# A change to a kernel

A Trainium2 kernel in Tile. Each change is traced through the code before it is run; then its result is given, and at the end why.

## The inputs

From the reference program:

~~~python
kernel_name = 'mk_adaln_ffn_d1_seqx_r4_cbbf86'
_drawn_inputs = setup_inputs
def setup_inputs(seed: int=0):
    np.random.seed(seed)
    _w = jnp.asarray
    def _rec_inputs():
        import jax
        import jax.numpy as jnp
        _rk = jax.random.key(seed)
        x = -7.109e-05 + 0.9999 * jax.random.normal(jax.random.fold_in(_rk, 1), (64, 64, 1024), jnp.float32)
        _lenS = 64 - jax.random.randint(jax.random.fold_in(_rk, 7), (64,), 0, max(1, 64 // 4) + 1, jnp.int32)
        _lenS2 = 64 - jax.random.randint(jax.random.fold_in(_rk, 8), (64,), 0, max(1, 64 // 4) + 1, jnp.int32)
        itok_B_0_15 = jax.random.randint(jax.random.fold_in(_rk, 11), (64,), 0, 16, jnp.int32)
        return (x, itok_B_0_15)
    x, itok_B_0_15 = _rec_inputs()
    def _L0_cond_setup():
        import jax, jax.numpy as jnp
        import numpy as np
        B, C, T = (64, 64, 1024)
        S, D = (16, 64)
        key = jax.random.key(seed)
        k1, k2, k3 = jax.random.split(key, 3)
        x = jax.random.normal(k1, (B, C, T), dtype=jnp.float32)
        condition = jax.random.randint(k2, (B,), 0, S, dtype=jnp.int64)
        bound = float(np.sqrt(6.0 / C))
        weights = jax.random.uniform(k3, (S, C, D), dtype=jnp.float32, minval=-bound, maxval=bound)
        return {'x': x, 'condition': condition, 'weights': weights}
    _L0_cond_all = _L0_cond_setup()
    _L0_cond_in = {k: v for k, v in _L0_cond_all.items() if k in ('weights',)}
    del _L0_cond_all
    def _L0_ffn_setup():
        import jax, jax.numpy as jnp
        import numpy as np
        NUM_EXPERTS = 4
        HIDDEN = 1024
        RANK = 8
        ALPHA = 8.0
        SCALE = ALPHA / RANK
        key = jax.random.key(seed)
        ks = jax.random.split(key, 6)
        B, T, H, E, R = (4, 1024, HIDDEN, NUM_EXPERTS, RANK)
        x = jax.random.normal(ks[0], (B, T, H), dtype=jnp.float32)
        W_up = jax.random.normal(ks[1], (H, H), dtype=jnp.float32) / np.sqrt(H)
        gate_w = jax.random.normal(ks[2], (E, H), dtype=jnp.float32) / np.sqrt(H)
        expert_bias = jnp.zeros((E,), dtype=jnp.float32)
        lora_A = jax.random.normal(ks[3], (E, R, H), dtype=jnp.float32) / np.sqrt(H)
        lora_B = jax.random.normal(ks[4], (E, H, R), dtype=jnp.float32) * 0.01
        return {'x': x, 'W_up': W_up, 'gate_w': gate_w, 'expert_bias': expert_bias, 'lora_A': lora_A, 'lora_B': lora_B}
    _L0_ffn_all = _L0_ffn_setup()
    _L0_ffn_in = {k: v for k, v in _L0_ffn_all.items() if k in ('W_up', 'gate_w', 'expert_bias', 'lora_A', 'lora_B')}
    del _L0_ffn_all
    return {'x': x, 'itok_B_0_15': itok_B_0_15, 'L0_cond_weights': _L0_cond_in['weights'], 'L0_ffn_W_up': _L0_ffn_in['W_up'], 'L0_ffn_gate_w': _L0_ffn_in['gate_w'], 'L0_ffn_expert_bias': _L0_ffn_in['expert_bias'], 'L0_ffn_lora_A': _L0_ffn_in['lora_A'], 'L0_ffn_lora_B': _L0_ffn_in['lora_B']}
def setup_inputs(seed=0):
    import zlib
    import numpy as np
    out = dict(_drawn_inputs(seed))
    spreads = {'L0_ffn_expert_bias': (0.0, 0.1)}
    factors = {}
    for name, (base, spread) in spreads.items():
        noise = np.random.default_rng([zlib.crc32(name.encode()), seed]).standard_normal(out[name].shape)
        drawn = base * np.exp(spread * noise) if base else spread * noise
        out[name] = jnp.asarray(drawn.astype(out[name].dtype))
    for name, factor in factors.items():
        out[name] = (out[name] * factor).astype(out[name].dtype)
    return out
~~~

## The kernel

This version passes the check below.

~~~python
from contextlib import ExitStack
import concourse.bass as bass
import concourse.tile as tile
from concourse import mybir
from concourse.masks import make_identity
from concourse._compat import with_exitstack
F32 = mybir.dt.float32
F32R = mybir.dt.float32r
BF16 = mybir.dt.bfloat16
I32 = mybir.dt.int32
ALU = mybir.AluOpType
AX = mybir.AxisListType
P = 128
KC = 8
E, R = 4, 8
ER = E * R
G = E + ER
WIDTHS = (354, 354, 352)
STARTS = (0, 354, 708)
NW = 1060
WARM = 32
GATE = (("lg", E), ("mx", 1), ("sc", E), ("m2", 1), ("zm", ER))
HALVES = (slice(0, 64), slice(64, 128))
BANKS = {"ups": 3, "dps": 2}
class InOrder:
    def __init__(self, tc, engine):
        self.tc, self.engine = tc, engine
    def __getattr__(self, name):
        fn = getattr(self.engine, name)
        return lambda *a, **k: self.tc.keep_in_program_order(fn(*a, **k))
@with_exitstack
def kernel_body(
    ctx: ExitStack,
    tc: tile.TileContext,
    x: bass.AP,
    xt: bass.AP,
    cond: bass.AP,
    cw: bass.AP,
    w: bass.AP,
    bias: bass.AP,
    lb: bass.AP,
    out: bass.AP,
):
    nc = tc.nc
    NP = x.shape[0]
    tensor, vector, scalar, pool = (
        InOrder(tc, e) for e in (nc.tensor, nc.vector, nc.scalar, nc.gpsimd)
    )
    cpool = ctx.enter_context(tc.tile_pool(name="const", bufs=1))
    stage = ctx.enter_context(tc.tile_pool(name="stage", bufs=6))
    xtp = ctx.enter_context(tc.tile_pool(name="xt", bufs=3))
    xsp = ctx.enter_context(tc.tile_pool(name="xsplit", bufs=3))
    xnp = ctx.enter_context(tc.tile_pool(name="xn", bufs=3))
    up = ctx.enter_context(tc.tile_pool(name="u", bufs=2))
    op = ctx.enter_context(tc.tile_pool(name="o", bufs=3))
    wsp = ctx.enter_context(tc.tile_pool(name="wsel", bufs=3))
    bdp = ctx.enter_context(tc.tile_pool(name="bd", bufs=3))
    sp = ctx.enter_context(tc.tile_pool(name="small", bufs=2))
    sidep = ctx.enter_context(tc.tile_pool(name="side", bufs=2))
    psum = ctx.enter_context(tc.tile_pool(name="ps", bufs=1, space=bass.MemoryType.PSUM))
    wh = [cpool.tile([P, KC, WIDTHS[j]], F32R, name=f"wh{j}") for j in range(3)]
    wl = [cpool.tile([P, KC, WIDTHS[j]], F32R, name=f"wl{j}") for j in range(3)]
    def split(hi, lo, src, engine=vector):
        scalar.copy(hi, src)
        engine.tensor_sub(lo, src, hi.bitcast(F32))
    ws, xts, xs, xns, ys, us, qs, zs, wsel, bd = ({} for _ in range(10))
    def load_x(i):
        t = xts[i] = xtp.tile([P, KC, P], F32, name="xt_sb")
        nc.sync.dma_start(t, xt[i])
    def split_x(i, k, engine=vector):
        if k.start == 0:
            xs[i] = [xsp.tile([P, KC, P], F32R, name=m) for m in ("xh", "xl")]
        h, lo = xs[i]
        split(h[:, k], lo[:, k], xts[i][:, k], engine)
    def load_xn(i):
        n = xnp.tile([P, KC * P], F32, name="xn")
        nc.sync.dma_start(n, x[i])
        xns[i] = n
    def load_w(j, k0, n=2):
        t = ws[j, k0] = stage.tile([P, 2, 354], F32, name="w_sb")[:, :n, : WIDTHS[j]]
        nc.sync.dma_start(t, w[j][:, k0 : k0 + n])
    def split_w(j, k0, n=2, engine=vector):
        split(wh[j][:, k0 : k0 + n], wl[j][:, k0 : k0 + n], ws.pop((j, k0)), engine)
    def main(pairs, j, hooks=(), names=("ups", "ups")):
        n = WIDTHS[j]
        ps = {i: psum.tile([P, 512], F32, name=m, bufs=BANKS[m]) for i, m in zip(pairs, names)}
        for k in range(KC):
            for i in pairs:
                h, lo = xs[i]
                o = ps[i][:, :n]
                tensor.matmul(o, h[:, k], wh[j][:, k], start=(k == 0), stop=False)
                tensor.matmul(o, h[:, k], wl[j][:, k], start=False, stop=False)
                tensor.matmul(o, lo[:, k], wh[j][:, k], start=False, stop=(k == KC - 1))
            for kk, fn in hooks:
                if kk == k:
                    fn()
        c = slice(STARTS[j], STARTS[j] + n)
        for i in pairs:
            if i == NP - 1 and j > 0:
                split(us[i][0][:, c], us[i][1][:, c], ps[i][:, :n])
                continue
            if j == 0:
                us[i] = [up.tile([P, NW], F32R, name=f"u{hf}") for hf in range(2)]
            for u, p in zip(us[i], HALVES):
                scalar.copy(u[p, c], ps[i][p, :n])
            for u, p, r in zip(us[i], HALVES, HALVES[::-1]):
                vector.tensor_sub(u[r, c], ps[i][p, :n], u[p, c].bitcast(F32))
    def load_cond(i):
        t = wsel[i] = wsp.tile([P, 2, 64], F32, name="wsel")
        for hf in range(2):
            pool.indirect_dma_start(
                out=t[:, hf],
                out_offset=None,
                in_=cw,
                in_offset=bass.IndirectOffsetOnAxis(ap=idx[:, 2 * i + hf : 2 * i + hf + 1], axis=0),
            )
    def split_cond(i):
        b = bd[i] = bdp.tile([P, 4, 64], F32R, name="bd")
        t = wsel.pop(i)
        split(b[:, 0:4:3], b[:, 1:3], t)
        if i == NP - 1:
            for hf, p in enumerate(HALVES):
                split(lastbd[p, 0, p], lastbd[p, 1, p], t[p, hf])
    def apply_cond(i, j):
        n = WIDTHS[j]
        c = slice(STARTS[j], STARTS[j] + n)
        s = slice(G if j == 0 else 0, n)
        d = slice(STARTS[j] + s.start - G, STARTS[j] + n - G)
        if j == 0:
            ys[i] = op.tile([P, KC * P], F32, name="y")
        side = sidep.tile([P, 354], F32, name="side")
        os_ = []
        for hf in range(2):
            o = psum.tile([P, 512], F32, name=f"o{hf}")
            b = bd[i][:, 2 * hf : 2 * hf + 2]
            tensor.matmul(o[:, :n], b, us[i][hf][:, c], start=True, stop=True)
            os_.append(o)
        o0, o1 = os_
        p0, p1 = HALVES
        scalar.copy(side[p0, :n], o0[p1, :n])
        vector.tensor_add(ys[i][p1, d], o1[p1, s], xns[i][p1, d])
        if j == 0:
            q = qs[i] = sp.tile([P, G], F32, name="q")
            vector.tensor_copy(q[p1], o1[p1, :G])
        scalar.copy(side[p1, :n], o1[p0, :n])
        vector.tensor_add(ys[i][p0, d], o0[p0, s], xns[i][p0, d])
        if j == 0:
            vector.tensor_copy(q[p0], o0[p0, :G])
            vector.tensor_add(q, q, side[:, :G])
        pool.tensor_add(ys[i][:, d], ys[i][:, d], side[:, s])
    def apply_whole(j):
        i, n = NP - 1, WIDTHS[j]
        h, lo = (u[:, STARTS[j] : STARTS[j] + n] for u in us[i])
        c = slice(STARTS[j] - G, STARTS[j] + n - G)
        o = psum.tile([P, 512], F32, name=f"o{j - 1}")[:, :n]
        tensor.matmul(o, lastbd[:, 0], h, start=True, stop=False)
        tensor.matmul(o, lastbd[:, 1], h, start=False, stop=False)
        tensor.matmul(o, lastbd[:, 0], lo, start=False, stop=True)
        vector.tensor_add(ys[i][:, c], o, xns[i][:, c])
        if j == 2:
            nc.sync.dma_start(out[i, :, c], ys[i][:, c])
    def gate(*pairs):
        t = {}
        for i in pairs:
            t[i] = {m: sp.tile([P, n], F32, name=m) for m, n in GATE}
            zs[i] = sp.tile([P, 3, ER], F32, name="z3")
        for i in pairs:
            vector.tensor_add(t[i]["lg"], qs[i][:, :E], bias_sb)
        for i in pairs:
            vector.reduce_max(t[i]["mx"], t[i]["lg"], AX.X)
        for i in pairs:
            vector.scalar_tensor_tensor(
                t[i]["sc"], t[i]["lg"], t[i]["mx"], rank, ALU.is_equal, ALU.mult
            )
        for i in pairs:
            vector.reduce_max(t[i]["m2"], t[i]["sc"], AX.X)
        for i in pairs:
            vector.scalar_tensor_tensor(
                t[i]["zm"].rearrange("p (e r) -> p e r", e=E),
                t[i]["sc"].unsqueeze(2).to_broadcast([P, E, R]),
                t[i]["m2"],
                qs.pop(i)[:, E:G].rearrange("p (e r) -> p e r", e=E),
                ALU.is_equal,
                ALU.mult,
            )
        for i in pairs:
            vector.tensor_copy(zs[i], t[i]["zm"].unsqueeze(1).to_broadcast([P, 3, ER]))
    def turn(i):
        zp = psum.tile([P, 512], F32, name="zps")
        tensor.transpose(zp[: 3 * ER, :P], zs[i].rearrange("p a b -> p (a b)"), ident)
        zt = zs[i] = sp.tile([3 * ER, P], F32R, name="zt", bufs=4)
        scalar.copy(zt, zp[: 3 * ER, :P])
        p = slice(2 * ER, 3 * ER)
        vector.tensor_sub(zt[p], zp[p, :P], zt[p].bitcast(F32))
    def delta(i, hf):
        o = psum.tile([P, 512], F32, name="dps", bufs=BANKS["dps"])
        d = slice(512 * hf, 512 * hf + 512)
        tensor.matmul(o, zs[i], b3[:, d], start=True, stop=True)
        y = ys[i]
        if i < NP - 1:
            vector.tensor_add(y[:, d], y[:, d], o)
            if hf == 1:
                nc.sync.dma_start(out[i], y)
            return
        n, m = xns[i], STARTS[2] - G - 512 * hf
        e = slice(d.start, d.start + min(m, 512))
        vector.tensor_add(y[:, e], y[:, e], o[:, : e.stop - e.start])
        if hf == 1:
            vector.tensor_add(n[:, e.stop :], n[:, e.stop :], o[:, m:])
            nc.sync.dma_start(out[i, :, : e.stop], y[:, : e.stop])
    warm = cpool.tile([P, P], BF16, name="warm")
    vector.memset(warm, 0.0)
    wps = psum.tile([P, 512], F32, name="zps")
    for a in range(WARM):
        tensor.matmul(wps[:, :128], warm, warm, start=True, stop=True)
    cond_sb = cpool.tile([P, 2 * NP], I32, name="cond_sb")
    x2 = cpool.tile([P, 2, KC, P], F32, name="x2")
    x2h = cpool.tile([P, 2, KC, P], F32R, name="x2h")
    x2l = cpool.tile([P, 2, KC, P], F32R, name="x2l")
    for k0, n in ((0, 1), (1, 1), (2, 2), (4, 2), (6, 2)):
        load_w(0, k0, n)
        split_w(0, k0, n)
        if k0 == 1:
            nc.sync.dma_start(cond_sb, cond.to_broadcast([P, 2 * NP]))
        k = slice(k0, k0 + n)
        nc.sync.dma_start(x2[:, :, k], xt[:2, :, k].rearrange("i p k r -> p i k r"))
        split(x2h[:, :, k], x2l[:, :, k], x2[:, :, k])
    for i in range(2):
        xs[i] = x2h[:, i], x2l[:, i]
    row = cpool.tile([P, 1], I32, name="row")
    for p in HALVES:
        pool.iota(row[p], pattern=[[0, 1]], base=0, channel_multiplier=1)
    rowf = cpool.tile([P, 1], F32, name="rowf")
    pool.tensor_copy(rowf, row)
    lastbd = cpool.tile([P, 2, P], F32R, name="lastbd")
    idx = cpool.tile([P, 2 * NP], I32, name="idx")
    pool.tensor_scalar(idx, cond_sb, 64.0, rowf, ALU.mult, ALU.add)
    for i in range(3):
        load_cond(i)
    ident = cpool.tile([P, P], F32, name="ident")
    make_identity(nc, ident)
    rank = cpool.tile([P, E], F32, name="rank")
    for e in range(E):
        pool.memset(rank[:, e : e + 1], float(E - e))
    bias_sb = cpool.tile([P, E], F32, name="bias_sb")
    pool.dma_start(bias_sb, bias.to_broadcast([P, E]))
    for k in range(0, KC, 2):
        load_w(1, k)
    load_w(2, 0)
    for i in range(2):
        load_xn(i)
    load_w(2, 2)
    halves = slice(0, KC // 2), slice(KC // 2, KC)
    def at(k, fn, *args):
        return k, lambda: fn(*args)
    main(
        (0, 1),
        0,
        (at(5, split_w, 1, 0), at(6, split_w, 1, 2), at(7, split_cond, 0), at(7, split_w, 1, 4)),
    )
    split_w(1, 6)
    for k in (4, 6):
        load_w(2, k)
    b3f = cpool.tile([3 * ER, KC * P], F32, name="b3f")
    for a in range(3):
        nc.sync.dma_start(b3f[ER * a : ER * a + ER], lb)
    b3 = cpool.tile([3 * ER, KC * P], F32R, name="b3")
    for i in range(2, 4):
        load_x(i)
    def split_b():
        scalar.copy(b3, b3f)
        p = slice(ER, 2 * ER)
        pool.tensor_sub(b3[p], b3f[p], b3[p].bitcast(F32))
    main(
        (0, 1),
        1,
        (
            at(1, split_w, 2, 0),
            at(2, split_cond, 1),
            at(4, apply_cond, 0, 0),
            at(5, split_w, 2, 2, 2, pool),
            at(6, apply_cond, 1, 0),
            at(7, split_w, 2, 4, 2, pool),
            at(7, split_w, 2, 6, 2, pool),
        ),
        ("ups", "dps"),
    )
    for p, q in zip(HALVES, HALVES[::-1]):
        pool.memset(lastbd[p, :, q].bitcast(F32), 0.0)
    main(
        (0, 1),
        2,
        (
            at(3, apply_cond, 0, 1),
            at(3, gate, 0, 1),
            at(4, split_x, 2, halves[0]),
            at(5, split_x, 2, halves[1]),
            at(6, apply_cond, 1, 1),
        ),
    )
    load_cond(3)
    main(
        (2,),
        0,
        (
            at(0, turn, 0),
            at(1, split_cond, 2),
            at(5, apply_cond, 0, 2),
            at(5, split_x, 3, halves[0]),
        ),
    )
    for i in range(2, NP):
        last = i == NP - 1
        if i > 2:
            h = [at(2, turn, i - 1)]
            if last:
                h += [at(5, delta, i - 1, 0), at(6, apply_cond, i - 1, 2)]
            else:
                h += [
                    at(3, split_x, i + 1, halves[0]),
                    at(5 if i > 3 else 6, apply_cond, i - 1, 2),
                    at(7, delta, i - 1, 0),
                ]
            if i == 3:
                h += [at(1, delta, 0, 1)]
            main((i,), 0, h)
        load_xn(i)
        if i + 2 < NP:
            load_x(i + 2)
            load_cond(i + 2)
        if last:
            h = [at(3, delta, i - 1, 1), at(4, apply_cond, i, 0), at(6, gate, i)]
        elif i == 2:
            h = [
                at(1, turn, 1),
                at(2, apply_cond, 1, 2),
                at(4, split_x, 3, halves[1]),
                at(5, split_b),
                at(7, apply_cond, 2, 0),
            ]
        else:
            h = [
                at(3, split_x, i + 1, halves[1]),
                at(5, apply_cond, i, 0),
                at(7, delta, i - 1, 1),
            ]
            if i == 3:
                h += [at(2, delta, 1, 0)]
        main((i,), 1, h)
        if last:
            h = [at(3, turn, i), at(3, apply_whole, 1), at(5, delta, i, 0), at(6, delta, i, 1)]
        else:
            h = [at(0, gate, i), at(3, split_cond, i + 1), at(5 if i > 2 else 7, apply_cond, i, 1)]
            if i == 2:
                h += [at(7, delta, 0, 0)]
            if i == 3:
                h += [at(6, delta, 1, 1)]
        main((i,), 2, h)
    apply_whole(2)
_OUTS = [((64, 64, 1024), 'float32')]
def kernel(**inputs):
    import numpy as _np
    import concourse.bacc as _bacc
    import concourse.tile as _tile
    from concourse import mybir as _mybir
    from concourse.bass_utils import run_bass_kernel_spmd as _run
    a = {n: _np.asarray(v) for n, v in inputs.items()}
    NP = 32
    x = a["x"].reshape(NP, P, KC * P)
    xt = x.reshape(NP, P, KC, P).transpose(0, 3, 2, 1)
    w = _np.concatenate(
        [a["L0_ffn_gate_w"], a["L0_ffn_lora_A"].reshape(ER, KC * P), a["L0_ffn_W_up"]]
    )
    w = w.T.reshape(KC, P, NW).transpose(1, 0, 2)
    arrays = {
        "x": x,
        "xt": xt,
        "cond": a["itok_B_0_15"].reshape(1, 2 * NP),
        "cw": a["L0_cond_weights"].reshape(16 * 64, 64),
        **{f"w{j}": w[:, :, STARTS[j] : STARTS[j] + WIDTHS[j]] for j in range(3)},
        "bias": a["L0_ffn_expert_bias"].reshape(1, E),
        "lb": a["L0_ffn_lora_B"].transpose(0, 2, 1).reshape(ER, KC * P),
    }
    arrays = {f"in_{n}_dram": _np.ascontiguousarray(v) for n, v in arrays.items()}
    nc = _bacc.Bacc("TRN2", target_bir_lowering=False, num_devices=1)
    args = {
        n: nc.dram_tensor(n, v.shape, _mybir.dt.from_np(v.dtype), kind="ExternalInput").ap()
        for n, v in arrays.items()
    }
    g = lambda n: args[f"in_{n}_dram"]
    y = nc.dram_tensor("out_0_dram", (NP, P, KC * P), F32, kind="ExternalOutput").ap()
    with _tile.TileContext(nc) as tc:
        kernel_body(
            tc, g("x"), g("xt"), g("cond"), g("cw"), [g("w0"), g("w1"), g("w2")], g("bias"), g("lb"), y
        )
    r = _run(nc, [arrays], core_ids=[0])
    return r.results[0]["out_0_dram"].reshape(64, 64, 1024)
~~~

## The check

Each version is built for the chip and then run in the instruction-level simulator with its race detector on. The run must end, and the outputs must be finite and agree with the reference within bounds. A version can fail by a data race, a semaphore race, a deadlock, NaN or inf, wrong values, a read of memory that it has not written, or a refusal by the build. The simulator fills memory that was never written with NaN and refuses most reads of bytes that still belong to an earlier tile. Tile gives a tile its slot at its first write; tiles of one tag take their slots in the order in which the code first writes them, while other ready work may be reordered; a deadlock over slots is found when the kernel is built.

## Change 1, to the kernel above

~~~diff
--- before.py
+++ after.py
@@ -12,16 +12,19 @@
 AX = mybir.AxisListType
 P = 128
 KC = 8
+KH = KC // 2
+H = KC * P
 E, R = 4, 8
 ER = E * R
 G = E + ER
-WIDTHS = (354, 354, 352)
-STARTS = (0, 354, 708)
-NW = 1060
+NW = G + H
+NB = NW // 2
+CUT = 264
+LEFT = 512 - CUT
+COLS = ((0, 354), (354, 354), (708, 352))
 WARM = 32
 GATE = (("lg", E), ("mx", 1), ("sc", E), ("m2", 1), ("zm", ER))
 HALVES = (slice(0, 64), slice(64, 128))
-BANKS = {"ups": 3, "dps": 2}
 class InOrder:
     def __init__(self, tc, engine):
         self.tc, self.engine = tc, engine
@@ -43,320 +46,385 @@
 ):
     nc = tc.nc
     NP = x.shape[0]
+    NG = NP // 2
     tensor, vector, scalar, pool = (
         InOrder(tc, e) for e in (nc.tensor, nc.vector, nc.scalar, nc.gpsimd)
     )
     cpool = ctx.enter_context(tc.tile_pool(name="const", bufs=1))
-    stage = ctx.enter_context(tc.tile_pool(name="stage", bufs=6))
-    xtp = ctx.enter_context(tc.tile_pool(name="xt", bufs=3))
-    xsp = ctx.enter_context(tc.tile_pool(name="xsplit", bufs=3))
-    xnp = ctx.enter_context(tc.tile_pool(name="xn", bufs=3))
+    xp = ctx.enter_context(tc.tile_pool(name="xhalf", bufs=6))
+    ap = ctx.enter_context(tc.tile_pool(name="a", bufs=4))
+    tp = ctx.enter_context(tc.tile_pool(name="t", bufs=10))
     up = ctx.enter_context(tc.tile_pool(name="u", bufs=2))
-    op = ctx.enter_context(tc.tile_pool(name="o", bufs=3))
+    yp = ctx.enter_context(tc.tile_pool(name="y", bufs=3))
     wsp = ctx.enter_context(tc.tile_pool(name="wsel", bufs=3))
-    bdp = ctx.enter_context(tc.tile_pool(name="bd", bufs=3))
     sp = ctx.enter_context(tc.tile_pool(name="small", bufs=2))
-    sidep = ctx.enter_context(tc.tile_pool(name="side", bufs=2))
     psum = ctx.enter_context(tc.tile_pool(name="ps", bufs=1, space=bass.MemoryType.PSUM))
-    wh = [cpool.tile([P, KC, WIDTHS[j]], F32R, name=f"wh{j}") for j in range(3)]
-    wl = [cpool.tile([P, KC, WIDTHS[j]], F32R, name=f"wl{j}") for j in range(3)]
-    def split(hi, lo, src, engine=vector):
-        scalar.copy(hi, src)
-        engine.tensor_sub(lo, src, hi.bitcast(F32))
-    ws, xts, xs, xns, ys, us, qs, zs, wsel, bd = ({} for _ in range(10))
-    def load_x(i):
-        t = xts[i] = xtp.tile([P, KC, P], F32, name="xt_sb")
-        nc.sync.dma_start(t, xt[i])
-    def split_x(i, k, engine=vector):
+    BLOCKS = ("B11", "B21", "T1", "B22", "T2", "T3", "T4")
+    wh = {b: cpool.tile([P, KH, NB], F32R, name=f"h{b}") for b in BLOCKS}
+    wl = {b: cpool.tile([P, KH, NB], F32R, name=f"l{b}") for b in BLOCKS}
+    raw, As, us, ys, wsel, zs, os_, ts = ({} for _ in range(8))
+    def temp(name):
+        return tp.tile([P, NB], F32, name=name, tag="t")
+    def load_half(i, hf):
+        t = raw[i, hf] = xp.tile([P, KH, P], F32, name="xh", tag="xh")
+        nc.sync.dma_start(t, xt[i][:, KH * hf : KH * hf + KH])
+    def sums(g, name):
+        a, b = 2 * g, 2 * g + 1
+        t = tp.tile([P, KH, P], F32, name=name, tag="t")
+        f, one, two = {
+            "S1": (pool.tensor_add, (b, 0), (b, 1)),
+            "S2": (pool.tensor_sub, (g, "S1"), (a, 0)),
+            "S3": (pool.tensor_sub, (a, 0), (b, 0)),
+            "S4": (pool.tensor_sub, (a, 1), (g, "S2")),
+        }[name]
+        f(t, raw[one], raw[two])
+        raw[g, name] = t
+    def source(g, name):
+        return {
+            "A11": (2 * g, 0),
+            "A12": (2 * g, 1),
+            "A21": (2 * g + 1, 0),
+            "A22": (2 * g + 1, 1),
+        }.get(name, (g, name))
+    def split_a(g, name, k=slice(0, KH)):
         if k.start == 0:
-            xs[i] = [xsp.tile([P, KC, P], F32R, name=m) for m in ("xh", "xl")]
-        h, lo = xs[i]
-        split(h[:, k], lo[:, k], xts[i][:, k], engine)
-    def load_xn(i):
-        n = xnp.tile([P, KC * P], F32, name="xn")
-        nc.sync.dma_start(n, x[i])
-        xns[i] = n
-    def load_w(j, k0, n=2):
-        t = ws[j, k0] = stage.tile([P, 2, 354], F32, name="w_sb")[:, :n, : WIDTHS[j]]
-        nc.sync.dma_start(t, w[j][:, k0 : k0 + n])
-    def split_w(j, k0, n=2, engine=vector):
-        split(wh[j][:, k0 : k0 + n], wl[j][:, k0 : k0 + n], ws.pop((j, k0)), engine)
-    def main(pairs, j, hooks=(), names=("ups", "ups")):
-        n = WIDTHS[j]
-        ps = {i: psum.tile([P, 512], F32, name=m, bufs=BANKS[m]) for i, m in zip(pairs, names)}
-        for k in range(KC):
-            for i in pairs:
-                h, lo = xs[i]
-                o = ps[i][:, :n]
-                tensor.matmul(o, h[:, k], wh[j][:, k], start=(k == 0), stop=False)
-                tensor.matmul(o, h[:, k], wl[j][:, k], start=False, stop=False)
-                tensor.matmul(o, lo[:, k], wh[j][:, k], start=False, stop=(k == KC - 1))
-            for kk, fn in hooks:
+            As[g, name] = [ap.tile([P, KH, P], F32R, name=m, tag=m) for m in ("ah", "al")]
+        h, lo = As[g, name]
+        src = raw[source(g, name)]
+        scalar.copy(h[:, k], src[:, k])
+        vector.tensor_sub(lo[:, k], src[:, k], h[:, k].bitcast(F32))
+    def load_b(q, k):
+        t = raw[q, k] = temp("wraw")
+        i, j = int(q[1]) - 1, int(q[2]) - 1
+        nc.sync.dma_start(t, w[j][:, KH * i + k])
+    def split_b(q, k):
+        scalar.copy(wh[q][:, k], raw[q, k])
+        vector.tensor_sub(wl[q][:, k], raw[q, k], wh[q][:, k].bitcast(F32))
+    def sum_b(q, k, engine=pool):
+        t = raw[q, k] = temp(q)
+        f, one, two = {
+            "T1": (engine.tensor_sub, "B12", "B11"),
+            "T3": (engine.tensor_sub, "B22", "B12"),
+            "T2": (engine.tensor_add, "T3", "B11"),
+            "T4": (engine.tensor_sub, "B21", "T2"),
+        }[q]
+        f(t, raw[one, k], raw[two, k])
+    def chain():
+        return psum.tile([P, 1024], F32, name="c", tag="c", bufs=3)
+    def product(c, g, a, b, first, hooks):
+        h, lo = As[g, a]
+        for k in range(KH):
+            for o, n in ((c[:, LEFT:512], slice(0, CUT)), (c[:, 512 : LEFT + NB], slice(CUT, NB))):
+                for m, (l, r) in enumerate(((h, wh[b]), (h, wl[b]), (lo, wh[b]))):
+                    tensor.matmul(
+                        o,
+                        l[:, k],
+                        r[:, k, n],
+                        start=first and k == 0 and m == 0,
+                        stop=k == KH - 1 and m == 2,
+                        skip_group_check=True,
+                    )
+            for kk, fn, *args in hooks:
                 if kk == k:
-                    fn()
-        c = slice(STARTS[j], STARTS[j] + n)
-        for i in pairs:
-            if i == NP - 1 and j > 0:
-                split(us[i][0][:, c], us[i][1][:, c], ps[i][:, :n])
-                continue
-            if j == 0:
-                us[i] = [up.tile([P, NW], F32R, name=f"u{hf}") for hf in range(2)]
-            for u, p in zip(us[i], HALVES):
-                scalar.copy(u[p, c], ps[i][p, :n])
-            for u, p, r in zip(us[i], HALVES, HALVES[::-1]):
-                vector.tensor_sub(u[r, c], ps[i][p, :n], u[p, c].bitcast(F32))
+                    fn(*args)
+    def body(c):
+        return c[:, LEFT : LEFT + NB]
+    def u_tiles(i):
+        if i not in us:
+            us[i] = [up.tile([P, NW], F32R, name=m, tag=m) for m in ("uh", "ul")]
+        return us[i]
+    def u_split(i, hf, src, engine):
+        n = slice(NB * hf, NB * hf + NB)
+        h, lo = u_tiles(i)
+        scalar.copy(h[:, n], src)
+        engine.tensor_sub(lo[:, n], src, h[:, n].bitcast(F32))
+    def u_of(i, hf, c):
+        u_split(i, hf, body(c), vector)
+    def u_sum(i, hf, c, t):
+        s = temp("usum")
+        vector.tensor_add(s, body(c), t)
+        u_split(i, hf, s, pool)
+    def keep(key, c):
+        t = ts[key] = temp("t")
+        scalar.copy(t, body(c))
+    def keep_sum(key, c, t):
+        s = ts[key] = temp("t")
+        vector.tensor_add(s, body(c), ts[t])
+    def load_y(i):
+        ys[i] = yp.tile([P, H], F32, name="y", tag="y")
+        nc.sync.dma_start(ys[i], x[i])
     def load_cond(i):
-        t = wsel[i] = wsp.tile([P, 2, 64], F32, name="wsel")
-        for hf in range(2):
-            pool.indirect_dma_start(
-                out=t[:, hf],
-                out_offset=None,
-                in_=cw,
-                in_offset=bass.IndirectOffsetOnAxis(ap=idx[:, 2 * i + hf : 2 * i + hf + 1], axis=0),
+        t = wsel[i] = wsp.tile([P, 64], F32, name="wsel")
+        pool.indirect_dma_start(
+            out=t,
+            out_offset=None,
+            in_=cw,
+            in_offset=bass.IndirectOffsetOnAxis(ap=idx[:, i : i + 1], axis=0),
+        )
+    def split_cond(i):
+        b, t = bd[i % len(bd)], wsel.pop(i)
+        for p in HALVES:
+            scalar.copy(b[p, 0, p], t[p])
+            vector.tensor_sub(b[p, 1, p], t[p], b[p, 0, p].bitcast(F32))
+    def place():
+        return psum.tile([P, 512], F32, name="o", tag="o", bufs=2)
+    def apply(i, j):
+        c0, n = COLS[j]
+        c = slice(c0, c0 + n)
+        b = bd[i % len(bd)]
+        uh, ul = us[i]
+        o = os_[i, j] = place()
+        for m, (l, r) in enumerate(((b[:, 0], uh), (b[:, 1], uh), (b[:, 0], ul))):
+            tensor.matmul(
+                o[:, :n], l, r[:, c], start=m == 0, stop=m == 2, skip_group_check=True
             )
-    def split_cond(i):
-        b = bd[i] = bdp.tile([P, 4, 64], F32R, name="bd")
-        t = wsel.pop(i)
-        split(b[:, 0:4:3], b[:, 1:3], t)
-        if i == NP - 1:
-            for hf, p in enumerate(HALVES):
-                split(lastbd[p, 0, p], lastbd[p, 1, p], t[p, hf])
-    def apply_cond(i, j):
-        n = WIDTHS[j]
-        c = slice(STARTS[j], STARTS[j] + n)
-        s = slice(G if j == 0 else 0, n)
-        d = slice(STARTS[j] + s.start - G, STARTS[j] + n - G)
-        if j == 0:
-            ys[i] = op.tile([P, KC * P], F32, name="y")
-        side = sidep.tile([P, 354], F32, name="side")
-        os_ = []
-        for hf in range(2):
-            o = psum.tile([P, 512], F32, name=f"o{hf}")
-            b = bd[i][:, 2 * hf : 2 * hf + 2]
-            tensor.matmul(o[:, :n], b, us[i][hf][:, c], start=True, stop=True)
-            os_.append(o)
-        o0, o1 = os_
-        p0, p1 = HALVES
-        scalar.copy(side[p0, :n], o0[p1, :n])
-        vector.tensor_add(ys[i][p1, d], o1[p1, s], xns[i][p1, d])
-        if j == 0:
-            q = qs[i] = sp.tile([P, G], F32, name="q")
-            vector.tensor_copy(q[p1], o1[p1, :G])
-        scalar.copy(side[p1, :n], o1[p0, :n])
-        vector.tensor_add(ys[i][p0, d], o0[p0, s], xns[i][p0, d])
-        if j == 0:
-            vector.tensor_copy(q[p0], o0[p0, :G])
-            vector.tensor_add(q, q, side[:, :G])
-        pool.tensor_add(ys[i][:, d], ys[i][:, d], side[:, s])
-    def apply_whole(j):
-        i, n = NP - 1, WIDTHS[j]
-        h, lo = (u[:, STARTS[j] : STARTS[j] + n] for u in us[i])
-        c = slice(STARTS[j] - G, STARTS[j] + n - G)
-        o = psum.tile([P, 512], F32, name=f"o{j - 1}")[:, :n]
-        tensor.matmul(o, lastbd[:, 0], h, start=True, stop=False)
-        tensor.matmul(o, lastbd[:, 1], h, start=False, stop=False)
-        tensor.matmul(o, lastbd[:, 0], lo, start=False, stop=True)
-        vector.tensor_add(ys[i][:, c], o, xns[i][:, c])
-        if j == 2:
-            nc.sync.dma_start(out[i, :, c], ys[i][:, c])
-    def gate(*pairs):
-        t = {}
-        for i in pairs:
-            t[i] = {m: sp.tile([P, n], F32, name=m) for m, n in GATE}
-            zs[i] = sp.tile([P, 3, ER], F32, name="z3")
-        for i in pairs:
-            vector.tensor_add(t[i]["lg"], qs[i][:, :E], bias_sb)
-        for i in pairs:
-            vector.reduce_max(t[i]["mx"], t[i]["lg"], AX.X)
-        for i in pairs:
-            vector.scalar_tensor_tensor(
-                t[i]["sc"], t[i]["lg"], t[i]["mx"], rank, ALU.is_equal, ALU.mult
-            )
-        for i in pairs:
-            vector.reduce_max(t[i]["m2"], t[i]["sc"], AX.X)
-        for i in pairs:
-            vector.scalar_tensor_tensor(
-                t[i]["zm"].rearrange("p (e r) -> p e r", e=E),
-                t[i]["sc"].unsqueeze(2).to_broadcast([P, E, R]),
-                t[i]["m2"],
-                qs.pop(i)[:, E:G].rearrange("p (e r) -> p e r", e=E),
-                ALU.is_equal,
-                ALU.mult,
-            )
-        for i in pairs:
-            vector.tensor_copy(zs[i], t[i]["zm"].unsqueeze(1).to_broadcast([P, 3, ER]))
+    def ycols(j):
+        c0, n = COLS[j]
+        s = G if j == 0 else 0
+        return slice(s, n), slice(c0 + s - G, c0 + n - G)
+    def gate(i):
+        q = os_[i, 0]
+        t = {m: sp.tile([P, n], F32, name=m) for m, n in GATE}
+        zs[i] = sp.tile([P, 3, ER], F32, name="z3")
+        vector.tensor_add(t["lg"], q[:, :E], bias_sb)
+        vector.reduce_max(t["mx"], t["lg"], AX.X)
+        vector.scalar_tensor_tensor(t["sc"], t["lg"], t["mx"], rank, ALU.is_equal, ALU.mult)
+        vector.reduce_max(t["m2"], t["sc"], AX.X)
+        vector.scalar_tensor_tensor(
+            t["zm"].rearrange("p (e r) -> p e r", e=E),
+            t["sc"].unsqueeze(2).to_broadcast([P, E, R]),
+            t["m2"],
+            q[:, E:G].rearrange("p (e r) -> p e r", e=E),
+            ALU.is_equal,
+            ALU.mult,
+        )
+        vector.tensor_copy(zs[i], t["zm"].unsqueeze(1).to_broadcast([P, 3, ER]))
     def turn(i):
-        zp = psum.tile([P, 512], F32, name="zps")
+        zp = place()
         tensor.transpose(zp[: 3 * ER, :P], zs[i].rearrange("p a b -> p (a b)"), ident)
-        zt = zs[i] = sp.tile([3 * ER, P], F32R, name="zt", bufs=4)
+        zt = zs[i] = sp.tile([3 * ER, P], F32R, name="zt")
         scalar.copy(zt, zp[: 3 * ER, :P])
         p = slice(2 * ER, 3 * ER)
         vector.tensor_sub(zt[p], zp[p, :P], zt[p].bitcast(F32))
-    def delta(i, hf):
-        o = psum.tile([P, 512], F32, name="dps", bufs=BANKS["dps"])
-        d = slice(512 * hf, 512 * hf + 512)
-        tensor.matmul(o, zs[i], b3[:, d], start=True, stop=True)
-        y = ys[i]
-        if i < NP - 1:
-            vector.tensor_add(y[:, d], y[:, d], o)
-            if hf == 1:
-                nc.sync.dma_start(out[i], y)
-            return
-        n, m = xns[i], STARTS[2] - G - 512 * hf
-        e = slice(d.start, d.start + min(m, 512))
-        vector.tensor_add(y[:, e], y[:, e], o[:, : e.stop - e.start])
-        if hf == 1:
-            vector.tensor_add(n[:, e.stop :], n[:, e.stop :], o[:, m:])
-            nc.sync.dma_start(out[i, :, : e.stop], y[:, : e.stop])
+    def delta(i, j):
+        s, d = ycols(j)
+        tensor.matmul(
+            os_[i, j][:, s], zs[i], b3[:, d], start=False, stop=True, skip_group_check=True
+        )
+    def evict(i, j):
+        s, d = ycols(j)
+        vector.tensor_add(ys[i][:, d], os_.pop((i, j))[:, s], ys[i][:, d])
+    def finish(i, j):
+        apply(i, j)
+        delta(i, j)
+        evict(i, j)
+    def store(i):
+        nc.sync.dma_start(out[i], ys.pop(i))
     warm = cpool.tile([P, P], BF16, name="warm")
     vector.memset(warm, 0.0)
-    wps = psum.tile([P, 512], F32, name="zps")
+    wps = place()
     for a in range(WARM):
-        tensor.matmul(wps[:, :128], warm, warm, start=True, stop=True)
-    cond_sb = cpool.tile([P, 2 * NP], I32, name="cond_sb")
-    x2 = cpool.tile([P, 2, KC, P], F32, name="x2")
-    x2h = cpool.tile([P, 2, KC, P], F32R, name="x2h")
-    x2l = cpool.tile([P, 2, KC, P], F32R, name="x2l")
-    for k0, n in ((0, 1), (1, 1), (2, 2), (4, 2), (6, 2)):
-        load_w(0, k0, n)
-        split_w(0, k0, n)
-        if k0 == 1:
-            nc.sync.dma_start(cond_sb, cond.to_broadcast([P, 2 * NP]))
-        k = slice(k0, k0 + n)
-        nc.sync.dma_start(x2[:, :, k], xt[:2, :, k].rearrange("i p k r -> p i k r"))
-        split(x2h[:, :, k], x2l[:, :, k], x2[:, :, k])
+        tensor.matmul(wps[:, :P], warm, warm, start=True, stop=True)
     for i in range(2):
-        xs[i] = x2h[:, i], x2l[:, i]
+        raw[i, 0] = xp.tile([P, KH, P], F32, name="xh", tag="xh")
+    for k in range(KH):
+        load_b("B11", k)
+        for i in range(2):
+            nc.sync.dma_start(raw[i, 0][:, k], xt[i][:, k])
+        split_b("B11", k)
+        split_a(0, "A11", slice(k, k + 1))
+        split_a(0, "A21", slice(k, k + 1))
+    cond_sb = cpool.tile([P, NP], I32, name="cond_sb")
+    for hf, p in enumerate(HALVES):
+        nc.sync.dma_start(cond_sb[p], cond[hf : hf + 1].to_broadcast([64, NP]))
     row = cpool.tile([P, 1], I32, name="row")
     for p in HALVES:
         pool.iota(row[p], pattern=[[0, 1]], base=0, channel_multiplier=1)
     rowf = cpool.tile([P, 1], F32, name="rowf")
     pool.tensor_copy(rowf, row)
-    lastbd = cpool.tile([P, 2, P], F32R, name="lastbd")
-    idx = cpool.tile([P, 2 * NP], I32, name="idx")
-    pool.tensor_scalar(idx, cond_sb, 64.0, rowf, ALU.mult, ALU.add)
-    for i in range(3):
-        load_cond(i)
     ident = cpool.tile([P, P], F32, name="ident")
     make_identity(nc, ident)
+    bd = [cpool.tile([P, 2, P], F32R, name=f"bd{n}") for n in range(4)]
+    for b in bd:
+        pool.memset(b.bitcast(F32), 0.0)
     rank = cpool.tile([P, E], F32, name="rank")
     for e in range(E):
         pool.memset(rank[:, e : e + 1], float(E - e))
     bias_sb = cpool.tile([P, E], F32, name="bias_sb")
     pool.dma_start(bias_sb, bias.to_broadcast([P, E]))
-    for k in range(0, KC, 2):
-        load_w(1, k)
-    load_w(2, 0)
+    idx = cpool.tile([P, NP], I32, name="idx")
+    pool.tensor_scalar(idx, cond_sb, 64.0, rowf, ALU.mult, ALU.add)
     for i in range(2):
-        load_xn(i)
-    load_w(2, 2)
-    halves = slice(0, KC // 2), slice(KC // 2, KC)
-    def at(k, fn, *args):
-        return k, lambda: fn(*args)
-    main(
-        (0, 1),
-        0,
-        (at(5, split_w, 1, 0), at(6, split_w, 1, 2), at(7, split_cond, 0), at(7, split_w, 1, 4)),
-    )
-    split_w(1, 6)
-    for k in (4, 6):
-        load_w(2, k)
-    b3f = cpool.tile([3 * ER, KC * P], F32, name="b3f")
-    for a in range(3):
-        nc.sync.dma_start(b3f[ER * a : ER * a + ER], lb)
-    b3 = cpool.tile([3 * ER, KC * P], F32R, name="b3")
-    for i in range(2, 4):
-        load_x(i)
-    def split_b():
+        load_cond(i)
+    for i in range(2):
+        load_half(i, 1)
+    for k in range(KH):
+        load_b("B21", k)
+    for k in range(KH):
+        load_b("B12", k)
+    def first_b21(k):
+        split_b("B21", k)
+    def first_t1(k):
+        sum_b("T1", k, vector)
+        split_b("T1", k)
+    def load_b3():
+        b3f = yp.tile([3 * ER, H], F32, name="b3f", tag="y")
+        for a in range(3):
+            nc.sync.dma_start(b3f[ER * a : ER * a + ER], lb)
         scalar.copy(b3, b3f)
         p = slice(ER, 2 * ER)
         pool.tensor_sub(b3[p], b3f[p], b3[p].bitcast(F32))
-    main(
-        (0, 1),
-        1,
-        (
-            at(1, split_w, 2, 0),
-            at(2, split_cond, 1),
-            at(4, apply_cond, 0, 0),
-            at(5, split_w, 2, 2, 2, pool),
-            at(6, apply_cond, 1, 0),
-            at(7, split_w, 2, 4, 2, pool),
-            at(7, split_w, 2, 6, 2, pool),
-        ),
-        ("ups", "dps"),
-    )
-    for p, q in zip(HALVES, HALVES[::-1]):
-        pool.memset(lastbd[p, :, q].bitcast(F32), 0.0)
-    main(
-        (0, 1),
-        2,
-        (
-            at(3, apply_cond, 0, 1),
-            at(3, gate, 0, 1),
-            at(4, split_x, 2, halves[0]),
-            at(5, split_x, 2, halves[1]),
-            at(6, apply_cond, 1, 1),
-        ),
-    )
+    b3 = cpool.tile([3 * ER, H], F32R, name="b3")
+    def load_more(k):
+        for q in ("B22", "B12", "B11", "B21"):
+            load_b(q, k)
+    def more_b(k):
+        sum_b("T3", k)
+        sum_b("T2", k)
+        sum_b("T4", k)
+        for q in ("T2", "T3", "T4"):
+            split_b(q, k)
+    c1, c2 = chain(), chain()
+    product(c1, 0, "A11", "B11", True, [(0, split_b, "B21", 0), (2, split_a, 0, "A12"), (3, split_b, "B21", 1)])
+    keep("t1", c1)
+    product(c2, 0, "A21", "B11", True, [(0, split_b, "B21", 2), (1, split_b, "B21", 3), (2, split_a, 0, "A22"), (3, first_t1, 0)])
+    for k in range(KH):
+        load_b("B22", k)
+    keep("tq", c2)
+    product(c1, 0, "A12", "B21", False, [(0, first_t1, 1), (2, first_t1, 2), (3, split_cond, 0)])
+    u_of(0, 0, c1)
+    for i in (3, 2):
+        for hf in range(2):
+            load_half(i, hf)
+    product(c2, 0, "A22", "B21", False, [(0, first_t1, 3), (1, split_b, "B22", 0), (2, split_b, "B22", 1), (3, apply, 0, 0)])
+    u_of(1, 0, c2)
+    load_y(0)
+    c3 = chain()
+    product(c3, 0, "A11", "T1", True, [(0, gate, 0), (1, split_b, "B22", 2), (2, split_b, "B22", 3), (3, split_cond, 1)])
+    load_b3()
+    load_y(1)
+    load_more(0)
+    load_cond(2)
+    product(c3, 0, "A12", "B22", False, [(0, turn, 0), (1, apply, 1, 0), (1, sums, 1, "S1"), (1, sums, 1, "S2"), (2, more_b, 0)])
+    u_sum(0, 1, c3, ts["t1"])
+    load_more(1)
     load_cond(3)
-    main(
-        (2,),
-        0,
-        (
-            at(0, turn, 0),
-            at(1, split_cond, 2),
-            at(5, apply_cond, 0, 2),
-            at(5, split_x, 3, halves[0]),
-        ),
-    )
-    for i in range(2, NP):
-        last = i == NP - 1
-        if i > 2:
-            h = [at(2, turn, i - 1)]
-            if last:
-                h += [at(5, delta, i - 1, 0), at(6, apply_cond, i - 1, 2)]
-            else:
-                h += [
-                    at(3, split_x, i + 1, halves[0]),
-                    at(5 if i > 3 else 6, apply_cond, i - 1, 2),
-                    at(7, delta, i - 1, 0),
-                ]
-            if i == 3:
-                h += [at(1, delta, 0, 1)]
-            main((i,), 0, h)
-        load_xn(i)
-        if i + 2 < NP:
-            load_x(i + 2)
-            load_cond(i + 2)
+    c1 = chain()
+    product(c1, 0, "A21", "T1", True, [(0, delta, 0, 0), (0, evict, 0, 0), (0, gate, 1), (1, more_b, 1)])
+    load_more(2)
+    product(c1, 0, "A22", "B22", False, [(0, turn, 1), (1, finish, 0, 1), (1, finish, 0, 2), (1, store, 0), (2, more_b, 2), (3, split_a, 1, "A11"), (3, delta, 1, 0), (3, evict, 1, 0)])
+    u_sum(1, 1, c1, ts["tq"])
+    load_more(3)
+    def steps(g):
+        a, b = 2 * g, 2 * g + 1
+        last = g == NG - 1
+        first = g == 1
+        nxt = not last
+        h = [[] for _ in range(7)]
+        pa, pb = a - 2, a - 1
+        def at(s, k, fn, *args):
+            h[s].append((k, fn, *args))
+        c = {}
+        cp = chains.get(g - 1)
+        if first:
+            at(0, 0, more_b, 3)
+            at(0, 1, split_a, g, "S2")
+            at(0, 2, split_a, g, "S1")
+            at(0, 3, finish, pb, 1)
+            at(1, 0, finish, pb, 2)
+            at(1, 0, store, pb)
+            at(1, 2, sums, g, "S3")
+            at(1, 2, sums, g, "S4")
+        else:
+            at(0, 0, split_a, g, "S1")
+            at(0, 0, lambda: u_sum(pb, 0, cp["c2"], ts["t1"]))
+            at(0, 1, turn, pa)
+            at(0, 3, delta, pa, 0)
+            at(1, 0, evict, pa, 0)
+            at(1, 1, finish, pa, 1)
+            at(1, 3, finish, pa, 2)
+            at(1, 3, store, pa)
+            at(2, 0, split_cond, pb)
+            at(2, 1, apply, pb, 0)
+            at(2, 2, gate, pb)
+            at(3, 1, turn, pb)
+            at(3, 3, delta, pb, 0)
+            at(3, 3, evict, pb, 0)
+            at(4, 1, finish, pb, 1)
+            at(4, 2, finish, pb, 2)
+            at(4, 2, store, pb)
+        at(1, 0, lambda: keep("t1", c["c1"]))
+        if not last:
+            order = [("c1", "A11", "B11"), ("c2", "S2", "T2"), ("c3", "S1", "T1"), ("c1", "A12", "B21"), ("c2", "S3", "T3"), ("c3", "S4", "B22"), ("c2", "A22", "T4")]
+            at(1, 1, split_a, g, "A12")
+            at(2, 0, lambda: keep_sum("t6", c["c2"], "t1"))
+            at(2, 1, split_a, g, "S3")
+            at(3, 0, lambda: keep_sum("t5", c["c3"], "t1"))
+            at(3, 1, split_a, g, "S4")
+            at(4, 0, lambda: u_of(a, 0, c["c1"]))
+            at(4, 1, split_a, g, "A22")
+            at(5, 0, lambda: u_sum(b, 1, c["c2"], ts["t5"]))
+            at(5, 0, split_cond, a)
+            at(5, 2, apply, a, 0)
+            at(6, 0, lambda: u_sum(a, 1, c["c3"], ts["t6"]))
+            at(6, 1, gate, a)
+            at(0, 3, load_half, b + 2, 0)
+            at(0, 3, load_half, b + 2, 1)
+            at(1, 3, load_half, a + 2, 0)
+            at(1, 3, load_half, a + 2, 1)
+            at(2, 1, load_cond, a + 2)
+            at(2, 1, load_cond, b + 2)
+            at(3, 1, sums, g + 1, "S1")
+            at(3, 2, sums, g + 1, "S2")
+            at(5, 1, split_a, g + 1, "A11")
+            at(5, 3, sums, g + 1, "S3")
+            at(6, 2, split_a, g + 1, "S2")
+            at(6, 3, sums, g + 1, "S4")
+        else:
+            order = [("c1", "A11", "B11"), ("c2", "S2", "T2"), ("c1", "A12", "B21"), ("c2", "S3", "T3"), ("c3", "S1", "T1"), ("c2", "A22", "T4"), ("c3", "S4", "B22")]
+            at(0, 1, split_a, g, "A12")
+            at(1, 1, split_a, g, "S3")
+            at(2, 0, lambda: keep_sum("t6", c["c2"], "t1"))
+            at(3, 0, lambda: u_of(a, 0, c["c1"]))
+            at(2, 2, split_a, g, "A22")
+            at(3, 2, split_a, g, "S4")
+            at(4, 0, lambda: keep_sum("t7", c["c2"], "t1"))
+            at(4, 0, split_cond, a)
+            at(4, 0, split_cond, b)
+            at(4, 3, apply, a, 0)
+            at(5, 0, lambda: u_sum(b, 1, c["c3"], ts["t7"]))
+            at(5, 0, gate, a)
+            at(5, 2, turn, a)
+            at(5, 3, delta, a, 0)
+            at(5, 3, evict, a, 0)
+            at(6, 0, lambda: u_sum(b, 0, c["c2"], ts["t1"]))
+            at(6, 3, apply, b, 0)
+        at(3, 2, load_y, a)
+        at(5, 2, load_y, b)
+        if not last:
+            pass
+        chains[g] = c
+        seen = set()
+        for s, (n, l, r) in enumerate(order):
+            if n not in seen:
+                c[n] = chain()
+            product(c[n], g, l, r, n not in seen, h[s])
+            seen.add(n)
         if last:
-            h = [at(3, delta, i - 1, 1), at(4, apply_cond, i, 0), at(6, gate, i)]
-        elif i == 2:
-            h = [
-                at(1, turn, 1),
-                at(2, apply_cond, 1, 2),
-                at(4, split_x, 3, halves[1]),
-                at(5, split_b),
-                at(7, apply_cond, 2, 0),
-            ]
-        else:
-            h = [
-                at(3, split_x, i + 1, halves[1]),
-                at(5, apply_cond, i, 0),
-                at(7, delta, i - 1, 1),
-            ]
-            if i == 3:
-                h += [at(2, delta, 1, 0)]
-        main((i,), 1, h)
-        if last:
-            h = [at(3, turn, i), at(3, apply_whole, 1), at(5, delta, i, 0), at(6, delta, i, 1)]
-        else:
-            h = [at(0, gate, i), at(3, split_cond, i + 1), at(5 if i > 2 else 7, apply_cond, i, 1)]
-            if i == 2:
-                h += [at(7, delta, 0, 0)]
-            if i == 3:
-                h += [at(6, delta, 1, 1)]
-        main((i,), 2, h)
-    apply_whole(2)
+            u_sum(a, 1, c["c3"], ts["t6"])
+            gate(b)
+            finish(a, 1)
+            turn(b)
+            delta(b, 0)
+            evict(b, 0)
+            finish(b, 1)
+            finish(a, 2)
+            store(a)
+            finish(b, 2)
+            store(b)
+    chains = {}
+    for g in range(1, NG):
+        steps(g)
 _OUTS = [((64, 64, 1024), 'float32')]
 def kernel(**inputs):
     import numpy as _np
@@ -375,9 +443,9 @@
     arrays = {
         "x": x,
         "xt": xt,
-        "cond": a["itok_B_0_15"].reshape(1, 2 * NP),
+        "cond": a["itok_B_0_15"].reshape(NP, 2).T,
         "cw": a["L0_cond_weights"].reshape(16 * 64, 64),
-        **{f"w{j}": w[:, :, STARTS[j] : STARTS[j] + WIDTHS[j]] for j in range(3)},
+        **{f"w{j}": w[:, :, NB * j : NB * j + NB] for j in range(2)},
         "bias": a["L0_ffn_expert_bias"].reshape(1, E),
         "lb": a["L0_ffn_lora_B"].transpose(0, 2, 1).reshape(ER, KC * P),
     }
@@ -391,7 +459,7 @@
     y = nc.dram_tensor("out_0_dram", (NP, P, KC * P), F32, kind="ExternalOutput").ap()
     with _tile.TileContext(nc) as tc:
         kernel_body(
-            tc, g("x"), g("xt"), g("cond"), g("cw"), [g("w0"), g("w1"), g("w2")], g("bias"), g("lb"), y
+            tc, g("x"), g("xt"), g("cond"), g("cw"), [g("w0"), g("w1")], g("bias"), g("lb"), y
         )
     r = _run(nc, [arrays], core_ids=[0])
     return r.results[0]["out_0_dram"].reshape(64, 64, 1024)
~~~

### Trace

1. Hunks, in the diff's order.
- Constants: WIDTHS, STARTS and BANKS go. KH=4, H=1024, NW=1060, NB=530, CUT=264, LEFT=248 and COLS arrive.
- Pools: new `xhalf` (6), `a` (4), `t` (10, one shared tag `t`), `y` (3); `u` is retagged; `stage`, `xt`, `xsplit`, `xn`, `o`, `bd` and `side` go.
- Weights: seven blocks, each a high and a low tile `[128, 4, 530]`.
- `main` becomes `product` over `chain` tiles (tag `c`, 3 slots of two banks); `place` has tag `o`, 2 slots of one bank.
- `apply`, `delta` and `evict` accumulate the correction in PSUM; `bd` is four persistent zeroed tiles.
- Startup, group 0 and `steps(g)` for g = 1..15 are new.
- Host: `cond` becomes `[2, 32]`, and `w` becomes two halves of 530 columns.

2. PSUM shapes. `c[:, LEFT:512]` is columns 248..511, 264 wide, in the first bank. `c[:, 512 : LEFT + NB]` is 512..777, 266 wide, in the second. The weight slices are 0:264 and 264:530, so the widths match. `start` is set once per bank, at k=0 and m=0 of a first product. The banks are 3*2 + 2*1 = 8. The Trainium skill's PSUM page gives 8 banks and a clear that covers one bank, so neither half clears the other's bits. This closes.

3. SBUF space, in bytes per partition with tiles rounded up to 32.
- Blocks: 14 * 8480 = 118720.
- `xhalf` 6*2048 = 12288; `a` 8*2048 = 16384; `t` 10*2144 = 21440; `u` 4*4256 = 17024; `y` 3*4096 = 12288; `wsel` 768.
- Small: 2*(32*4 + 128 + 384 + 512) = 2304.
- Constants: warm 256, cond 128, row 32, rowf 32, ident 512, bd 4096, rank 32, bias 32, idx 128, b3 4096, together 9344.
- Sum: 118720 + 12288 + 16384 + 21440 + 17024 + 12288 + 768 + 2304 + 9344 = 210560.

The skill's SBUF page leaves about 208 KiB. The sum fits by about 2,300 bytes.

4. Is the algebra right? S1=A21+A22, S2=S1-A11, S3=A11-A21, S4=A12-S2; T3=B22-B12, T2=T3+B11, T4=B21-T2. For a middle group, g=7: t1 = A11·B11, and t6 = S2·T2 + t1. The `c2` chain then adds S3·T3, and with t5 = S1·T1 + t1 gives the lower right block. Adding A22·T4 and t1 gives the lower left. `c3` = S1·T1 + S4·B22, plus t6, gives the upper right. `ts["t1"]` is read by the next group's hook (0,0), before its own `keep` at (1,0). The values close.

5. Operands: pool adds and subtracts take only SBUF (`raw`, `s`), and PSUM reads are on vector and scalar. `bd` is zeroed before `split_cond` writes its diagonal blocks. `delta` runs with `start=False` onto columns that `apply` wrote with `start=True`. No fault here.

6. Tag `t`, 10 slots. The first writes, in code order at startup, are:
- tiles 1–4: `load_b("B11", k)`, k = 0..3;
- tiles 5–8: `load_b("B21", k)`;
- tiles 9–12: `load_b("B12", k)`;
- tile 13: `keep("t1", c1)`, by `scalar.copy(t, body(c))`.

Which of the first twelve can be free when tile 13 is to be written?

7. The B11 tiles: `split_b("B11", k)` reads them, but so does `sum_b("T1", k, vector)`, whose table gives `(engine.tensor_sub, "B12", "B11")`. The first such read is `first_t1, 0`, a k=3 hook of the second product, `product(c2, 0, "A21", "B11", ...)`, which is written after `keep("t1", c1)`. All four B11 tiles are still live, and so are all four B12 tiles, read by the same calls.

8. The B21 tiles: the first product's hooks are `(0, split_b, "B21", 0), (2, split_a, 0, "A12"), (3, split_b, "B21", 1)`. They release tiles 5 and 6. `(0, split_b, "B21", 2), (1, split_b, "B21", 3)` are hooks of the second product, after the `keep`. Tiles 7 and 8 stay live.

9. Count: tiles 1–10 fill the ten slots (B11 four, B21 four, B12 two). B12 k=2 and k=3 take the slots that B21 k=0 and k=1 release. Live then: B11 four, B21 two, B12 four, ten in all. Tile 13 finds no free slot.

10. Can anything release a slot without tile 13? Take B21 k=2. Its readers are `scalar.copy(wh[q][:, k], raw[q, k])` and the vector subtraction after it. `scalar` is an `InOrder` wrapper, and each call goes through `self.tc.keep_in_program_order`. The copy for B21 k=2 therefore stays behind the `keep` copy on the scalar engine, and the `keep` copy waits for the slot that B21 k=2 holds. B21 k=3 is further behind on the same engine.

11. Might a B11 or B12 tile go first? `first_t1(0)` first writes a new tile `T1` of tag `t`, which by the order of first writes comes after tile 13, and its subtraction stands on vector behind the B21 k=2 subtraction, which needs the blocked scalar copy. So this exit is shut too.

12. Might the two late B12 loads yield their slots to tile 13? They go through `nc.sync`, which is not wrapped, but tiles of one tag are first written in code order, so tiles 11 and 12 precede 13. They also depend only on B21 k=0 and k=1, whose splits can run. The cycle is therefore reached on every schedule: `keep` of t1 waits for a slot, the slot waits for a reader, and the reader waits behind `keep`.

13. Remaining places, briefly. Tag `o` in the first groups: `apply(0,0)` holds one slot through `gate` and the transpose `turn(0)`, which uses the other; `apply(1,0)` follows once `turn` has been read, and then `evict(0,0)` releases the first. No second cycle shows there. In the last group `apply(a,0)`, `turn(a)`, `evict(a,0)`, then `apply(b,0)` and `finish(a,1)` likewise need at most two.

14. Weighing: space, banks and algebra close. The finding is the eleventh live tile of tag `t` at `keep("t1", c1)`, with every release behind it in program order. It needs no timing, and the slots are assigned at build time, before any value is computed. The forecast is a deadlock over slots found by the build.

Verdict before the run: it deadlocks (chance of passing: 6 in 100).

### Result

The version deadlocked.

~~~text
DeadlockException: Deadlock detected!
Tile wsel_534 (needed by I-537, InstDMACopy from kernel.py::33) is waiting for a slot of tag 'wsel' (without tag= or offset=, a tile's tag is its name) of pool 'wsel' (bufs=3); all of that tag's slots are held by wsel_207, wsel_211, wsel_469.
Tile t_270 (needed by I-271, InstTensorCopy from kernel.py::33) is waiting for a slot of tag 't' (without tag= or offset=, a tile's tag is its name) of pool 't' (bufs=10); all of that tag's slots are held by wraw_133, wraw_147, wraw_157, wraw_167, wraw_223, wraw_225, wraw_227, wraw_229, wraw_231, wraw_233.
Tile xh_722 (needed by I-723, InstDMACopy from kernel.py::70) is waiting for a slot of tag 'xh' (without tag= or offset=, a tile's tag is its name) of pool 'xhalf' (bufs=6); all of that tag's slots are held by xh_217, xh_358, xh_360, xh_362, xh_364, xh_720.
Tile y_837 (needed by I-838, InstDMACopy from kernel.py::155) is waiting for a slot of tag 'y' (without tag= or offset=, a tile's tag is its name) of pool 'y' (bufs=3); all of that tag's slots are held by b3f_453, y_406, y_459.
If the tiles on a line above must be live at the same time, raise bufs= for their tag or give some of them another tag.
  line 460, in kernel: with _tile.TileContext(nc) as tc:
~~~

## Trying a fix

Step 9 found it: `t_270` is `keep("t1", c1)`, facing ten held `wraw` slots. Repair must put the `B12` loads behind it. The `B22` loads repeat the slip before `keep("tq", c2)`, demanding twelve; `load_cond, b + 2` would make four `wsel` tiles in three slots.

~~~diff
--- before.py
+++ after.py
@@ -261,6 +261,4 @@
     for k in range(KH):
         load_b("B21", k)
-    for k in range(KH):
-        load_b("B12", k)
     def first_b21(k):
         split_b("B21", k)
@@ -288,10 +286,12 @@
     product(c1, 0, "A11", "B11", True, [(0, split_b, "B21", 0), (2, split_a, 0, "A12"), (3, split_b, "B21", 1)])
     keep("t1", c1)
+    for k in range(KH):
+        load_b("B12", k)
     product(c2, 0, "A21", "B11", True, [(0, split_b, "B21", 2), (1, split_b, "B21", 3), (2, split_a, 0, "A22"), (3, first_t1, 0)])
-    for k in range(KH):
-        load_b("B22", k)
     keep("tq", c2)
     product(c1, 0, "A12", "B21", False, [(0, first_t1, 1), (2, first_t1, 2), (3, split_cond, 0)])
     u_of(0, 0, c1)
+    for k in range(KH):
+        load_b("B22", k)
     for i in (3, 2):
         for hf in range(2):
@@ -374,5 +374,5 @@
             at(1, 3, load_half, a + 2, 1)
             at(2, 1, load_cond, a + 2)
-            at(2, 1, load_cond, b + 2)
+            at(5, 1, load_cond, b + 2)
             at(3, 1, sums, g + 1, "S1")
             at(3, 2, sums, g + 1, "S2")
~~~

Live `t` tiles become seven at `keep("t1", c1)`, ten at the first `T1`, eight at `keep("tq", c2)` and at most nine afterwards. `wsel` stays at three, since `split_cond, a` runs at (5, 0). No space is added, so the estimated 2,300 or so spare bytes remain. The other tags count through within their slots. The main risks are that tight space estimate and wrong values or a race that the deadlock hid; both weigh less than the closed counts. Chance of passing: 79 in 100.

The patched version passed the check.

The run confirms that the reordered version builds and agrees with the reference; it was not run on a chip. It does not test any hunk alone, so the need for the `load_cond` move stays unproven. The patch cures the slot fault without an extra slot and keeps all of change 1. It gives up early loading: `B12` now takes slots after `t1`, and `B22` after `tq`. No other place is shown to need mending. The word "must" in the try is too strong for the `B12` loads: with only the load of k=3 behind `keep("t1", c1)`, the count there would be four `B11`, two `B21`, three `B12` and `t1`, which is ten.

## Why change 1 failed

A tile of tag `t` gets its slot at its first write, in code order, so a waiting first write must not stand ahead of every reader that could free a slot for it, on an engine kept in program order. The stated first-write order and the code's `keep_in_program_order` give this rule. Before the change, raw weights had the tag `w_sb`, with one split as each tile's reader, and no kept result shared it.

On a chip. The build stops while the instructions are being ordered, so no program exists and nothing reaches a chip.

The trace in hindsight. The forecast was right. Steps 6 to 12 decided it, and they hold. Step 13 looked for further cycles only in tag `o`. It left the later `B22` loads uncounted: by the same rule they would block `tq`, and the patched version moves them too. The `wsel` count of four is right. The message shows `wsel_469`, by code order the tile of `load_cond(2)`, already holding a slot, although the pool subtraction in `load_b3` before it needs a scalar copy behind the blocked `keep`. The gathers were therefore not held in pool order there.

To carry over. When loads, temporaries and kept results share one tag, list its first writes in code order and count the live tiles at each. Where a count exceeds the slots, check whether every release that could make room stands behind the waiting instruction, directly or through what it reads, on an engine kept in program order. Repeat the count for every tag.
